# A change to a kernel

A Trainium2 kernel in Tile for eight cores. Each change is traced through the code before it is run; then its result is given, and at the end why.

## The inputs

From the reference program:

~~~python
kernel_name = 'mk_flamingo_gated_d1_seqx_r2_9602ef'
~~~

The reference program's inputs, by name, type and shape, before any split over the cores:

~~~text
x: bfloat16 [4, 1024, 1024]
ctx_1024: bfloat16 [4, 1024, 512]
g_xattn: bfloat16 [1]
g_ffn: bfloat16 [1]
L0_xattn_Wq: bfloat16 [128, 512]
L0_xattn_bq: bfloat16 [128]
L0_xattn_Wk: bfloat16 [128, 512]
L0_xattn_bk: bfloat16 [128]
L0_ffn_W: bfloat16 [1024, 1024]
L0_ffn_b: bfloat16 [1024]
L0_ffn_lora_A: bfloat16 [8, 16, 1024]
L0_ffn_lora_B: bfloat16 [8, 1024, 16]
L0_ffn_gate_w: bfloat16 [8, 1024]
L0_ffn_gate_b: bfloat16 [8]
~~~

## The kernel

This version passes the check below.

~~~python
import concourse.bass as bass
import concourse.tile as tile
from concourse import mybir
from concourse.libnrt import (
    PhysicalAddress,
    get_dma_mask_from_physical,
    logical_to_physical_core_id,
)
from concourse.masks import make_identity
BF = mybir.dt.bfloat16
F32 = mybir.dt.float32
F32R = mybir.dt.float32r
ALU = mybir.AluOpType
ACTF = mybir.ActivationFunctionType
AX = mybir.AxisListType
POOL = mybir.EngineType.Pool
def input_shard_spec():
    bat = ("core_a", "core_b")
    all8 = ("core_a", "core_b", "hbm")
    return {
        "x": (bat, "hbm", None),
        "ctx_1024": (bat, None, None),
        "L0_ffn_W": (all8, None),
        "L0_ffn_lora_A": (all8, None, None),
        "L0_ffn_lora_B": (None, all8, None),
        "L0_ffn_gate_w": (all8, None),
    }
def _bcast(ap, n):
    return ap.rearrange("(o d) -> o d", o=1).to_broadcast([128, n])
def kernel(tc, ins, outs):
    nc = tc.nc
    out = outs[0]
    x, ctx = ins["x"], ins["ctx_1024"]
    FW = 146
    PB = 8 * FW
    PAY = PB + 128
    pieces = [(lt, 512 * j, 512) for lt in range(3) for j in range(2)]
    pieces += [(3, 0, 512), (3, 512, 256), (3, 768, 256)]
    NP = len(pieces)
    with (
        tc.sbuf_pool(name="const", bufs=1) as cp,
        tc.sbuf_pool(name="work", bufs=2) as wp,
        tc.sbuf_pool(name="small", bufs=4) as sp,
        tc.psum_pool(name="pst", bufs=2) as pst,
        tc.psum_pool(name="psm", bufs=2) as psm,
    ):
        KT = cp.tile([128, 1024], F32R, name="KT")
        PT_own = [cp.tile([128, 2, 8, 128], BF, name=f"PT_own{i}") for i in range(2)]
        PT_sib = [cp.tile([128, 2, 8, 128], BF, name=f"PT_sib{i}") for i in range(2)]
        pay = cp.tile([128, PAY], BF, name="pay")
        WT = cp.tile([128, 8, PAY], BF, name="WT")
        ots = [cp.tile([128, pieces[i][2]], BF, name=f"ot{i}") for i in range(NP)]
        recv = [cp.tile([128, 7, pieces[i][2]], BF, name=f"recv{i}") for i in range(NP)]
        nc.scalar.preload_act_table_set("natural_log_exp_and_others")
        ctx_sb = cp.tile([128, 8, 512], BF, name="ctx_sb")
        ctx_v = ctx.rearrange("b (t p) c -> p (b t) c", p=128)
        wqk = cp.tile([128, 2, 512], BF, name="wqk")
        bqk = cp.tile([128, 2], BF, name="bqk")
        gts = cp.tile([128, 2], BF, name="gts")
        x_sb = cp.tile([128, 4, 1024], BF, name="x_sb")
        W_sb = cp.tile([128, 1024], BF, name="W_sb")
        ag = cp.tile([17, 1024], BF, name="ag")
        lb = cp.tile([128, 8, 16], BF, name="lb")
        b_sb = cp.tile([128, 1024], BF, name="b_sb")
        gb_sb = cp.tile([128, 8], BF, name="gb_sb")
        ident = cp.tile([128, 128], BF, name="ident")
        warm = cp.tile([128, 512], BF, name="warm")
        eps = cp.tile([128, 1], F32, name="eps")
        iota8 = cp.tile([128, 8], F32, name="iota8")
        bg = cp.tile([128, 1024], F32, name="bg")
        x1 = [cp.tile([128, 1024], F32, name=f"x1_{i}") for i in range(4)]
        wT = cp.tile([128, 2, 4, 128], BF, name="wT")
        cT = cp.tile([128, 4, 4, 256], BF, name="cT")
        QT = cp.tile([128, 512], F32R, name="QT")
        bqf = cp.tile([128, 2], F32, name="bqf")
        th = cp.tile([128, 2], F32, name="th")
        ng1 = cp.tile([128, 1], F32, name="ng1")
        xT = cp.tile([128, 4, 8, 128], BF, name="xT")
        pay_f = pay[:, 0:PB].rearrange("p (q f) -> p q f", q=8)
        nc.scalar.dma_start(wqk[:, 0], ins["L0_xattn_Wk"][:, :])
        for i in range(4):
            nc.sync.dma_start(ctx_sb[:, 2 * i : 2 * i + 2], ctx_v[:, 2 * i : 2 * i + 2])
        nc.scalar.dma_start(wqk[:, 1], ins["L0_xattn_Wq"][:, :])
        make_identity(nc, ident[:])
        with nc.allow_non_contiguous_dma("bias columns"):
            nc.gpsimd.dma_start(bqk[:, 0:1], ins["L0_xattn_bk"].rearrange("(d o) -> d o", o=1))
            nc.gpsimd.dma_start(bqk[:, 1:2], ins["L0_xattn_bq"].rearrange("(d o) -> d o", o=1))
        nc.gpsimd.dma_start(gts[:, 0:1], _bcast(ins["g_xattn"], 1))
        nc.gpsimd.dma_start(gts[:, 1:2], _bcast(ins["g_ffn"], 1))
        nc.gpsimd.dma_start(lb[:], ins["L0_ffn_lora_B"].rearrange("e o r -> o e r"))
        nc.gpsimd.dma_start(b_sb[:], _bcast(ins["L0_ffn_b"], 1024))
        nc.gpsimd.dma_start(gb_sb[:], _bcast(ins["L0_ffn_gate_b"], 8))
        x_v = x.rearrange("b (t p) c -> p (b t) c", p=128)
        nc.sync.dma_start(x_sb[:, 0:2], x_v[:, 0:2])
        nc.sync.dma_start(W_sb[:], ins["L0_ffn_W"][:, :])
        nc.sync.dma_start(ag[0:16], ins["L0_ffn_lora_A"].rearrange("e r d -> (e r) d"))
        nc.sync.dma_start(ag[16:17], ins["L0_ffn_gate_w"][:, :])
        nc.sync.dma_start(x_sb[:, 2:4], x_v[:, 2:4])
        pid_sp = nc.sync.partition_id()
        nc.vector.memset(warm[:], 0.0)
        nc.vector.memset(eps[:], 1e-5)
        nc.vector.memset(pay_f[:, :, 145:146], 0.0)
        order = {mybir.EngineType.PE, mybir.EngineType.Activation, mybir.EngineType.DVE, POOL, mybir.EngineType.SP}
        with (
            tc.collective(
                replica_groups=[list(range(8))],
                shared_outs=[WT[:]] + [t[:] for t in PT_sib] + [t[:] for t in recv],
                sems=4 + NP,
            ) as cc,
            tc.manual_schedule(engines=order),
        ):
            s_w, s_p0, s_p1, s_l = cc.sems[:4]
            s_out = cc.sems[4:]
            def route(arm, t):
                me = arm.logical % 8
                ph = logical_to_physical_core_id(
                    arm.logical - me + t, arm.node_id_4, trn_type="TRN2"
                )
                pa = PhysicalAddress.from_phys(ph, node_id=arm.node_id_4)
                return pa, get_dma_mask_from_physical(arm.pa.phys, ph)
            def send_sib(dst, src, sem):
                counts = set()
                for arm in tc.SwitchCoreId([POOL]):
                    pa, mask = route(arm, (arm.logical % 8) ^ 1)
                    cc.remote_dma(
                        dst, src, remote_sem=sem, pid=pa.pnc, routing_id=pa.rid, dma_engine_mask=mask
                    )
                    counts.add(mask.bit_count())
                (n,) = counts
                return n
            def send_out(i, src):
                for arm in tc.SwitchCoreId([POOL]):
                    me = arm.logical % 8
                    if me == 0:
                        total = 0
                        for r in range(1, 8):
                            ph = logical_to_physical_core_id(
                                arm.logical + r, arm.node_id_4, trn_type="TRN2"
                            )
                            total += get_dma_mask_from_physical(ph, arm.pa.phys).bit_count()
                        cc.wait_inc(s_out[i], total, acquire=[recv[i][:]])
                    else:
                        pa, mask = route(arm, 0)
                        cc.remote_dma(
                            recv[i][:, me - 1],
                            src,
                            remote_sem=s_out[i],
                            pid=pa.pnc,
                            routing_id=pa.rid,
                            dma_engine_mask=mask,
                            local_sem=s_l,
                        )
                        if i == NP - 1:
                            cc.wait_inc(
                                s_l,
                                NP * mask.bit_count(),
                                acquire_for_writing=[t[:] for t in ots],
                                block_collective=True,
                            )
            h_dve = nc.vector.partition_id() % 2
            h_pe = nc.tensor.partition_id() % 2
            wps = psm.tile([128, 512], F32, name="mm")
            for i in range(6):
                nc.tensor.matmul(wps[:], warm[:, 0:128], warm[:], start=True, stop=True)
            def w_t(j):
                pw = pst.tile([128, 4, 128], BF, name="tp")
                for c in range(4):
                    nc.tensor.transpose(pw[:, c], wqk[:, j, c * 128 : (c + 1) * 128], ident[:])
                nc.vector.tensor_copy(wT[:, j], pw[:])
            def c_t(g):
                for h in range(2):
                    pc = pss.tile([128, 2, 2, 128], BF, name="ct")
                    for t in range(2):
                        for c in range(2):
                            cc_ = (2 * h + c) * 128
                            nc.tensor.transpose(pc[:, c, t], ctx_sb[:, 2 * g + t, cc_ : cc_ + 128], ident[:])
                    src = pc[:].rearrange("p c t n -> p c (t n)")
                    if h == 0:
                        nc.vector.tensor_copy(cT[:, g, 0:2], src)
                    else:
                        nc.scalar.copy(cT[:, g, 2:4], src)
            def proj(pk, j, src, dst, g):
                for c in range(4):
                    nc.tensor.matmul(pk[:], wT[:, j, c], src(c), start=(c == 0), stop=(c == 3))
                d = dst[:, g * 256 : (g + 1) * 256]
                if g % 2 == 0:
                    nc.vector.tensor_scalar(
                        out=d, in0=pk[:], scalar1=bqf[:, j : j + 1], scalar2=None, op0=ALU.add
                    )
                else:
                    nc.scalar.activation(d, pk[:], ACTF.Identity, bias=bqf[:, j : j + 1], scale=1.0)
            def proj_k(g):
                pk = psm.tile([128, 256], F32, name="mm")
                proj(pk, 0, lambda c: cT[:, g, c], KT, g)
            def proj_q(g):
                pk = pst.tile([128, 256], F32, name="tp")
                proj(pk, 1, lambda c: cT[:, bass.ds(h_pe * 2 + g, 1), c], QT, g)
            with tc.psum_pool(name="pss", bufs=4, reuse_waits="tile") as pss:
                w_t(0)
                c_t(0)
                c_t(1)
                nc.vector.tensor_copy(bqf[:], bqk[:])
                w_t(1)
                proj_k(0)
                proj_k(1)
                c_t(2)
                c_t(3)
                proj_k(2)
                proj_k(3)
                proj_q(0)
                proj_q(1)
            nc.scalar.activation(th[:], gts[:], ACTF.Exp, scale=2.0)
            nc.vector.tensor_scalar_add(th[:], th[:], 1.0)
            nc.vector.reciprocal(th[:], th[:])
            nc.vector.tensor_scalar(out=th[:], in0=th[:], scalar1=-2.0, scalar2=1.0, op0=ALU.mult, op1=ALU.add)
            nc.vector.tensor_scalar(out=ng1[:], in0=th[:, 0:1], scalar1=-1.0, scalar2=None, op0=ALU.mult)
            def x_t(j, u):
                pt = psm.tile([128, 2, 4, 128], BF, name="mm")
                for t in range(2):
                    for k in range(4):
                        c0 = 512 * j + 128 * k
                        nc.tensor.transpose(pt[:, t, k], x_sb[:, 2 * u + t, c0 : c0 + 128], ident[:])
                return pt
            def x_e(j, u, pt, eng):
                dst = xT[:, 2 * u : 2 * u + 2, 4 * j : 4 * j + 4]
                if eng == 0:
                    nc.vector.tensor_copy(dst, pt)
                else:
                    nc.scalar.copy(dst, pt)
            def pay_w():
                pwt = pst.tile([128, 8, 128], BF, name="tp")
                for q in range(8):
                    nc.tensor.transpose(pwt[:, q], W_sb[:, q * 128 : (q + 1) * 128], ident[:])
                nc.scalar.activation(pay_f[:, :, 0:128], pwt[:], ACTF.Copy, scale=th[:, 1:2])
            def pay_t():
                pag = pst.tile([128, 8, 18], BF, name="tp")
                for q in range(8):
                    nc.tensor.transpose(pag[:, q, 0:17], ag[:, q * 128 : (q + 1) * 128], ident[0:17, 0:17])
                plb = pst.tile([128, 128], BF, name="tp")
                nc.tensor.transpose(plb[:], lb[:].rearrange("p e r -> p (e r)"), ident[:])
                return pag, plb
            def pay_send(pag, plb):
                nc.vector.tensor_copy(pay_f[:, :, 128:145], pag[:, :, 0:17])
                nc.vector.tensor_scalar(
                    out=pay[:, PB:PAY], in0=plb[:], scalar1=th[:, 1:2], scalar2=None, op0=ALU.mult
                )
                return cc.remote_dma_broadcast_einops(
                    WT[:], pay[:], remote_sem=s_w, repeat="R p f -> S p R f"
                )
            def xm_mm(lt, j, pm, gs=(0, 1)):
                PT = (PT_own, PT_sib)[j]
                for g in gs:
                    for k in range(8):
                        nc.tensor.matmul(
                            pm[:, g * 256 : (g + 1) * 256].rearrange("p (a b) -> p a b", a=2),
                            xT[:, lt, k],
                            PT[g][:, :, k],
                            start=(k == 0),
                            stop=(k == 7),
                        )
            with tc.psum_pool(name="psb", bufs=2, reuse_waits="tile") as psb:
                pes, Ps, dgs, pts = {}, {}, {}, {}
                def e_mm(qt):
                    pe = psb.tile([128, 2, 512], F32, name="big")
                    pes[qt] = pe
                    for j in range(2):
                        nc.tensor.matmul(
                            pe[:, j],
                            QT[:, qt * 128 : (qt + 1) * 128],
                            KT[:, j * 512 : (j + 1) * 512],
                            start=True,
                            stop=True,
                        )
                def soft(qt):
                    pe = pes[qt]
                    nm = sp.tile([128, 1], F32, name="nm")
                    nc.vector.tensor_reduce(out=nm[:], in_=pe[:], axis=AX.XY, op=ALU.max, negate=True)
                    P = wp.tile([128, 1024], BF, name="P")
                    sm = sp.tile([128, 1], F32, name="sm")
                    nc.scalar.activation(
                        P[:], pe[:].rearrange("p a b -> p (a b)"), ACTF.Exp, bias=nm[:], scale=1.0, accum_out=sm[:]
                    )
                    Ps[qt] = P
                    dgs[qt] = sm
                def diag(qt):
                    sc = sp.tile([128, 1], F32, name="sc")
                    nc.vector.reciprocal(sc[:], dgs[qt][:])
                    dg = sp.tile([128, 128], BF, name="dg")
                    nc.vector.tensor_scalar(
                        out=dg[:], in0=ident[:], scalar1=sc[:], scalar2=th[:, 0:1], op0=ALU.mult, op1=ALU.mult
                    )
                    dgs[qt] = dg
                def p_t(qt):
                    for hf in range(2):
                        pt = pst.tile([128, 4, 128], F32, name="tp")
                        pts[qt, hf] = pt
                        for k in range(4):
                            kk = 4 * hf + k
                            nc.tensor.matmul(
                                pt[:, k], Ps[qt][:, kk * 128 : (kk + 1) * 128], dgs[qt][:], start=True, stop=True
                            )
                def p_e(qt, hf, eng):
                    dst = PT_own[qt // 2][:, qt % 2, 4 * hf : 4 * hf + 4]
                    if eng == 0:
                        nc.vector.tensor_copy(dst, pts[qt, hf][:])
                    else:
                        nc.scalar.copy(dst, pts[qt, hf][:])
                x0 = x_t(0, 0)
                e_mm(0)
                e_mm(1)
                pay_w()
                plds = pay_t()
                x_e(0, 0, x0[:], 1)
                soft(0)
                soft(1)
                n_w = pay_send(*plds)
                x0 = x_t(1, 0)
                diag(0)
                e_mm(2)
                p_t(0)
                p_e(0, 0, 1)
                soft(2)
                e_mm(3)
                diag(1)
                p_e(0, 1, 0)
                p_t(1)
                p_e(1, 0, 1)
                p_e(1, 1, 1)
                soft(3)
                n_p = send_sib(PT_sib[0][:], PT_own[0][:], s_p0)
                xu = psb.tile([128, 2, 2, 4, 128], BF, name="big")
                for j in range(2):
                    for t in range(2):
                        for k in range(4):
                            c0 = 512 * j + 128 * k
                            nc.tensor.transpose(xu[:, j, t, k], x_sb[:, 2 + t, c0 : c0 + 128], ident[:])
                diag(2)
                x_e(1, 0, x0[:], 0)
                p_t(2)
                diag(3)
                p_e(2, 0, 0)
                p_e(2, 1, 1)
                p_t(3)
                p_e(3, 0, 1)
                p_e(3, 1, 0)
                send_sib(PT_sib[1][:], PT_own[1][:], s_p1)
                x_e(0, 1, xu[:, 0], 1)
                x_e(1, 1, xu[:, 1], 0)
            nc.gpsimd.iota(
                iota8[:], [[1, 8]], base=0, channel_multiplier=0, allow_small_or_imprecise_dtypes=True
            )
            nc.gpsimd.tensor_scalar(
                out=bg[:], in0=b_sb[:], scalar1=th[:, 1:2], scalar2=0.0, op0=ALU.mult, op1=ALU.add
            )
            cc.wait_inc(s_p0, n_p, acquire=[PT_sib[0][:]])
            cc.wait_inc(s_p1, n_p, acquire=[PT_sib[1][:]])
            cc.wait_inc(s_w, n_w, acquire=[WT[:]])
            def stats(src, tag):
                st = sp.tile([128, 2, 6], F32, name="st" + tag)
                for j in range(2):
                    nc.vector.bn_stats(st[:, j], src[:, 512 * j : 512 * j + 512])
                mv = sp.tile([128, 2], F32, name="mv" + tag)
                nc.vector.bn_aggr(mv[:], st[:].rearrange("p a b -> p (a b)"))
                rs = sp.tile([128, 1], F32, name="rs" + tag)
                nc.scalar.activation(rs[:], mv[:, 1:2], ACTF.Ln, bias=eps[:], scale=1.0)
                nc.scalar.activation(rs[:], rs[:], ACTF.Exp, scale=-0.5)
                return mv, rs
            xrs, xnb, st1, x1bs, X1Ts, pxas, xgTs = {}, {}, {}, {}, {}, {}, {}
            xmv = {}
            def x_stats(lt):
                xmv[lt], xrs[lt] = stats(x_sb[:, lt], "x")
            def xm_ev(lt, j, pm):
                cols = bass.ds(h_dve * 512 if j == 0 else 512 - h_dve * 512, 512)
                nc.vector.scalar_tensor_tensor(
                    out=x1[lt][:, cols], in0=pm[:], scalar=xrs[lt][:], in1=x_sb[:, lt, cols], op0=ALU.mult, op1=ALU.add
                )
            def xm(lt, j):
                pm = psm.tile([128, 512], F32, name="mm")
                xm_mm(lt, j, pm)
                xm_ev(lt, j, pm)
            def ln(lt):
                mv, rs = stats(x1[lt][:], "1")
                nm = sp.tile([128, 1], F32, name="nm1")
                nc.vector.tensor_scalar(out=nm[:], in0=mv[:, 0:1], scalar1=-1.0, scalar2=None, op0=ALU.mult)
                nc.scalar.activation(nm[:], nm[:], ACTF.Copy, scale=rs[:])
                nb = sp.tile([128, 1], F32, name="nb")
                nc.vector.tensor_scalar(
                    out=nb[:], in0=xmv[lt][:, 0:1], scalar1=xrs[lt][:], scalar2=ng1[:], op0=ALU.mult, op1=ALU.mult
                )
                xnb[lt] = nb
                x1n = wp.tile([128, 1024], BF, name="x1n")
                x1b = cp.tile([128, 1024], F32, name=f"x1b{lt}")
                st1[lt] = (x1n, rs, nm)
                x1bs[lt] = x1b
                norm(lt, 0)
            def norm(lt, j):
                x1n, rs, nm = st1[lt]
                cols = slice(512 * j, 512 * j + 512)
                nc.scalar.activation(x1n[:, cols], x1[lt][:, cols], ACTF.Identity, bias=nm[:], scale=rs[:])
            def addb(lt):
                nc.gpsimd.tensor_tensor(out=x1bs[lt][:], in0=x1[lt][:], in1=bg[:], op=ALU.add)
            def x1_t(lt):
                pt = pst.tile([128, 8, 128], BF, name="tp")
                for k in range(8):
                    nc.tensor.transpose(pt[:, k], st1[lt][0][:, k * 128 : (k + 1) * 128], ident[:])
                X1T = wp.tile([128, 8, 128], BF, name="X1T")
                nc.scalar.copy(X1T[:], pt[:])
                X1Ts[lt] = X1T
            def xa(lt):
                pxa = pso.tile([128, 8, 17], F32, name="pxa", bufs=1)
                for k in range(8):
                    nc.tensor.matmul(
                        pxa[:], X1Ts[lt][:, k], WT[:, :, k * FW + 128 : k * FW + 145], start=(k == 0), stop=(k == 7)
                    )
                lg = sp.tile([128, 8], F32, name="lg")
                nc.vector.tensor_tensor(out=lg[:], in0=pxa[:, :, 16], in1=gb_sb[:], op=ALU.add)
                m8 = sp.tile([128, 8], F32, name="m8")
                i8 = sp.tile([128, 8], mybir.dt.uint32, name="i8")
                nc.vector.max_with_indices(m8[:], i8[:], lg[:])
                i2 = sp.tile([128, 2], F32, name="i2")
                nc.vector.tensor_copy(i2[:], i8[:, 0:2])
                e = sp.tile([128, 1], F32, name="e")
                nc.scalar.activation(e[:], m8[:, 0:1], ACTF.Exp, bias=m8[:, 1:2], scale=-1.0)
                gb = sp.tile([128, 8], F32, name="gb")
                nc.vector.tensor_scalar(
                    out=gb[:], in0=iota8[:], scalar1=i2[:, 1:2], scalar2=e[:], op0=ALU.is_equal, op1=ALU.mult
                )
                ga = sp.tile([128, 8], F32, name="ga")
                nc.vector.scalar_tensor_tensor(
                    out=ga[:], in0=iota8[:], scalar=i2[:, 0:1], in1=gb[:], op0=ALU.is_equal, op1=ALU.add
                )
                den = sp.tile([128, 1], F32, name="den")
                nc.vector.tensor_scalar_add(den[:], e[:], 1.0)
                nc.vector.reciprocal(den[:], den[:])
                xg = sp.tile([128, 8, 16], BF, name="xg")
                nc.vector.scalar_tensor_tensor(
                    out=xg[:], in0=pxa[:, :, 0:16], scalar=den[:],
                    in1=ga[:].unsqueeze(2).to_broadcast([128, 8, 16]), op0=ALU.mult, op1=ALU.mult,
                )
                xgTs[lt] = xg
            def xg_t(lt):
                pg = pst.tile([128, 128], BF, name="tp")
                nc.tensor.transpose(pg[:], xgTs[lt][:].rearrange("p e r -> p (e r)"), ident[:])
                xgT = sp.tile([128, 128], BF, name="xgT")
                nc.vector.tensor_copy(xgT[:], pg[:])
                xgTs[lt] = xgT
            pos = {}
            def w_mm(i):
                lt, c0, cw = pieces[i]
                r0, nr = c0 // 128, cw // 128
                po = pso.tile([128, 512], F32, name="po")
                pov = po[:, 0:cw].rearrange("p (a b) -> p a b", a=nr)
                for k in range(8):
                    nc.tensor.matmul(
                        pov, X1Ts[lt][:, k], WT[:, r0 : r0 + nr, k * FW : k * FW + 128], start=(k == 0), stop=False
                    )
                pos[i] = (po, pov)
            def w_out(i):
                lt, c0, cw = pieces[i]
                r0, nr = c0 // 128, cw // 128
                po, pov = pos[i]
                nc.tensor.matmul(pov, xgTs[lt][:], WT[:, r0 : r0 + nr, PB:PAY], start=False, stop=True)
                ot = ots[i]
                nc.vector.scalar_tensor_tensor(
                    out=ot[:], in0=po[:, 0:cw], scalar=xnb[lt][:], in1=x1bs[lt][:, c0 : c0 + cw],
                    op0=ALU.add, op1=ALU.add,
                )
                send_out(i, ot[:])
                ov = out.rearrange("b (h t p) c -> t p (b h) c", h=2, p=128)[lt]
                cols = slice(c0, c0 + cw)
                nc.sync.dma_start(ov[:, 0, cols], ot[:], cond=(pid_sp == 0))
                nc.sync.dma_start(ov[:, 1:8, cols], recv[i][:], cond=(pid_sp == 0))
            with tc.psum_pool(name="pso", bufs=3, reuse_waits="tile") as pso:
                x_stats(0)
                xm(0, 0)
                x_stats(1)
                xm(1, 0)
                x_stats(2)
                xm(2, 0)
                x_stats(3)
                xm(0, 1)
                ln(0)
                norm(0, 1)
                addb(0)
                xm(1, 1)
                ln(1)
                addb(1)
                xm(3, 0)
                x1_t(0)
                norm(1, 1)
                xm(2, 1)
                xa(0)
                w_mm(0)
                ln(2)
                addb(2)
                x1_t(1)
                xg_t(0)
                w_out(0)
                w_mm(1)
                w_out(1)
                xa(1)
                norm(2, 1)
                w_mm(2)
                x1_t(2)
                xg_t(1)
                w_out(2)
                xm(3, 1)
                ln(3)
                addb(3)
                w_mm(3)
                w_out(3)
                xa(2)
                norm(3, 1)
                w_mm(4)
                x1_t(3)
                xg_t(2)
                w_out(4)
                w_mm(5)
                w_out(5)
                xa(3)
                w_mm(6)
                w_mm(7)
                xg_t(3)
                w_out(6)
                w_out(7)
                w_mm(8)
                w_out(8)
~~~

## The check

Each version is built for the chip and then run in the instruction-level simulator with its race detector on. The run must end, and the outputs must be finite and agree with the reference within bounds. A version can fail by a data race, a semaphore race, a deadlock, NaN or inf, wrong values, a read of memory that it has not written, or a refusal by the build. The simulator fills memory that was never written with NaN and refuses most reads of bytes that still belong to an earlier tile. Tile gives a tile its slot at its first write; tiles of one tag take their slots in the order in which the code first writes them, while other ready work may be reordered; a deadlock over slots is found when the kernel is built.

## Change 1, to the kernel above

~~~diff
--- before.py
+++ after.py
@@ -35,7 +35,7 @@
     PB = 8 * FW
     PAY = PB + 128
     pieces = [(lt, 512 * j, 512) for lt in range(3) for j in range(2)]
-    pieces += [(3, 0, 512), (3, 512, 256), (3, 768, 256)]
+    pieces += [(3, 256 * j, 256) for j in range(4)]
     NP = len(pieces)
     with (
         tc.sbuf_pool(name="const", bufs=1) as cp,
@@ -80,11 +80,11 @@
         nc.scalar.dma_start(wqk[:, 0], ins["L0_xattn_Wk"][:, :])
         for i in range(4):
             nc.sync.dma_start(ctx_sb[:, 2 * i : 2 * i + 2], ctx_v[:, 2 * i : 2 * i + 2])
+        with nc.allow_non_contiguous_dma("bias columns"):
+            nc.scalar.dma_start(bqk[:, 0:1], ins["L0_xattn_bk"].rearrange("(d o) -> d o", o=1))
+            nc.scalar.dma_start(bqk[:, 1:2], ins["L0_xattn_bq"].rearrange("(d o) -> d o", o=1))
         nc.scalar.dma_start(wqk[:, 1], ins["L0_xattn_Wq"][:, :])
         make_identity(nc, ident[:])
-        with nc.allow_non_contiguous_dma("bias columns"):
-            nc.gpsimd.dma_start(bqk[:, 0:1], ins["L0_xattn_bk"].rearrange("(d o) -> d o", o=1))
-            nc.gpsimd.dma_start(bqk[:, 1:2], ins["L0_xattn_bq"].rearrange("(d o) -> d o", o=1))
         nc.gpsimd.dma_start(gts[:, 0:1], _bcast(ins["g_xattn"], 1))
         nc.gpsimd.dma_start(gts[:, 1:2], _bcast(ins["g_ffn"], 1))
         nc.gpsimd.dma_start(lb[:], ins["L0_ffn_lora_B"].rearrange("e o r -> o e r"))
@@ -158,10 +158,10 @@
                                 block_collective=True,
                             )
             h_dve = nc.vector.partition_id() % 2
-            h_pe = nc.tensor.partition_id() % 2
             wps = psm.tile([128, 512], F32, name="mm")
             for i in range(6):
                 nc.tensor.matmul(wps[:], warm[:, 0:128], warm[:], start=True, stop=True)
+            h_pe = nc.tensor.partition_id() % 2
             def w_t(j):
                 pw = pst.tile([128, 4, 128], BF, name="tp")
                 for c in range(4):
@@ -228,10 +228,10 @@
                 else:
                     nc.scalar.copy(dst, pt)
             def pay_w():
-                pwt = pst.tile([128, 8, 128], BF, name="tp")
+                pwt = psm.tile([128, 8, 128], BF, name="mm")
                 for q in range(8):
                     nc.tensor.transpose(pwt[:, q], W_sb[:, q * 128 : (q + 1) * 128], ident[:])
-                nc.scalar.activation(pay_f[:, :, 0:128], pwt[:], ACTF.Copy, scale=th[:, 1:2])
+                return pwt
             def pay_t():
                 pag = pst.tile([128, 8, 18], BF, name="tp")
                 for q in range(8):
@@ -239,11 +239,12 @@
                 plb = pst.tile([128, 128], BF, name="tp")
                 nc.tensor.transpose(plb[:], lb[:].rearrange("p e r -> p (e r)"), ident[:])
                 return pag, plb
-            def pay_send(pag, plb):
-                nc.vector.tensor_copy(pay_f[:, :, 128:145], pag[:, :, 0:17])
+            def pay_send(pwt, pag, plb):
                 nc.vector.tensor_scalar(
-                    out=pay[:, PB:PAY], in0=plb[:], scalar1=th[:, 1:2], scalar2=None, op0=ALU.mult
-                )
+                    out=pay_f[:, :, 0:128], in0=pwt[:], scalar1=th[:, 1:2], scalar2=None, op0=ALU.mult
+                )
+                nc.scalar.copy(pay_f[:, :, 128:145], pag[:, :, 0:17])
+                nc.scalar.activation(pay[:, PB:PAY], plb[:], ACTF.Copy, scale=th[:, 1:2])
                 return cc.remote_dma_broadcast_einops(
                     WT[:], pay[:], remote_sem=s_w, repeat="R p f -> S p R f"
                 )
@@ -306,19 +307,19 @@
                     else:
                         nc.scalar.copy(dst, pts[qt, hf][:])
                 x0 = x_t(0, 0)
+                x_e(0, 0, x0[:], 1)
                 e_mm(0)
                 e_mm(1)
-                pay_w()
+                pwt = pay_w()
                 plds = pay_t()
-                x_e(0, 0, x0[:], 1)
                 soft(0)
                 soft(1)
-                n_w = pay_send(*plds)
                 x0 = x_t(1, 0)
                 diag(0)
                 e_mm(2)
                 p_t(0)
                 p_e(0, 0, 1)
+                n_w = pay_send(pwt, *plds)
                 soft(2)
                 e_mm(3)
                 diag(1)
@@ -369,6 +370,18 @@
             xmv = {}
             def x_stats(lt):
                 xmv[lt], xrs[lt] = stats(x_sb[:, lt], "x")
+            def x_stats_act(lt):
+                mv = sp.tile([128, 2], F32, name="mva")
+                scr = wp.tile([128, 1024], BF, name="x1n")
+                nc.scalar.activation(scr[:], x_sb[:, lt], ACTF.Copy, scale=-1.0 / 1024, accum_out=mv[:, 1:2])
+                ss = sp.tile([128, 1], F32, name="ss")
+                scr = wp.tile([128, 1024], BF, name="x1n")
+                nc.scalar.activation(scr[:], x_sb[:, lt], ACTF.Square, bias=mv[:, 1:2], scale=1.0, accum_out=ss[:])
+                rs = sp.tile([128, 1], F32, name="rsa")
+                nc.scalar.activation(rs[:], ss[:], ACTF.Ln, bias=eps[:], scale=1.0 / 1024)
+                nc.scalar.activation(rs[:], rs[:], ACTF.Exp, scale=-0.5)
+                nc.scalar.activation(mv[:, 0:1], mv[:, 1:2], ACTF.Copy, scale=-1.0)
+                xmv[lt], xrs[lt] = mv, rs
             def xm_ev(lt, j, pm):
                 cols = bass.ds(h_dve * 512 if j == 0 else 512 - h_dve * 512, 512)
                 nc.vector.scalar_tensor_tensor(
@@ -445,16 +458,17 @@
                 nc.vector.tensor_copy(xgT[:], pg[:])
                 xgTs[lt] = xgT
             pos = {}
-            def w_mm(i):
+            def w_mm(i, ks=range(8)):
                 lt, c0, cw = pieces[i]
                 r0, nr = c0 // 128, cw // 128
-                po = pso.tile([128, 512], F32, name="po")
-                pov = po[:, 0:cw].rearrange("p (a b) -> p a b", a=nr)
-                for k in range(8):
+                if ks[0] == 0:
+                    po = pso.tile([128, 512], F32, name="po")
+                    pos[i] = (po, po[:, 0:cw].rearrange("p (a b) -> p a b", a=nr))
+                for k in ks:
                     nc.tensor.matmul(
-                        pov, X1Ts[lt][:, k], WT[:, r0 : r0 + nr, k * FW : k * FW + 128], start=(k == 0), stop=False
+                        pos[i][1], X1Ts[lt][:, k], WT[:, r0 : r0 + nr, k * FW : k * FW + 128],
+                        start=(k == 0), stop=False,
                     )
-                pos[i] = (po, pov)
             def w_out(i):
                 lt, c0, cw = pieces[i]
                 r0, nr = c0 // 128, cw // 128
@@ -472,56 +486,60 @@
                 nc.sync.dma_start(ov[:, 1:8, cols], recv[i][:], cond=(pid_sp == 0))
             with tc.psum_pool(name="pso", bufs=3, reuse_waits="tile") as pso:
                 x_stats(0)
+                x_stats(1)
+                x_stats_act(2)
+                x_stats_act(3)
                 xm(0, 0)
-                x_stats(1)
                 xm(1, 0)
-                x_stats(2)
                 xm(2, 0)
-                x_stats(3)
                 xm(0, 1)
                 ln(0)
                 norm(0, 1)
                 addb(0)
+                xm(3, 0)
                 xm(1, 1)
                 ln(1)
                 addb(1)
-                xm(3, 0)
                 x1_t(0)
                 norm(1, 1)
                 xm(2, 1)
                 xa(0)
                 w_mm(0)
+                xg_t(0)
+                x1_t(1)
                 ln(2)
                 addb(2)
-                x1_t(1)
-                xg_t(0)
                 w_out(0)
+                norm(2, 1)
                 w_mm(1)
                 w_out(1)
                 xa(1)
-                norm(2, 1)
                 w_mm(2)
                 x1_t(2)
+                w_mm(3, range(0, 2))
                 xg_t(1)
                 w_out(2)
                 xm(3, 1)
                 ln(3)
                 addb(3)
-                w_mm(3)
+                w_mm(3, range(2, 8))
                 w_out(3)
                 xa(2)
                 norm(3, 1)
                 w_mm(4)
                 x1_t(3)
+                w_mm(5, range(0, 3))
                 xg_t(2)
                 w_out(4)
-                w_mm(5)
+                xa(3)
+                w_mm(5, range(3, 8))
                 w_out(5)
-                xa(3)
                 w_mm(6)
-                w_mm(7)
                 xg_t(3)
                 w_out(6)
+                w_mm(7)
                 w_out(7)
                 w_mm(8)
                 w_out(8)
+                w_mm(9)
+                w_out(9)
~~~

### Trace

1. The hunks in order.
 - `pieces`: row tile 3 becomes four pieces of 256 columns. NP goes from 9 to 10, and `ots`, `recv` and `sems=4 + NP` follow.
 - The `bqk` loads move from the gpsimd queue to the scalar queue.
 - `h_pe` is read after the warm-up matmuls.
 - `pay_w`: `pwt` moves from pool `pst`, tag "tp", to `psm`, tag "mm", and its evacuation leaves the function.
 - `pay_send` now evacuates `pwt` on VectorE, and `pag` and `plb` on ScalarE.
 - Attention sequence: `x_e(0, 0, ...)` is earlier, and `pay_send` is after `p_t(0)` and `p_e(0, 0, 1)`.
 - `x_stats_act` is new: tags "mva", "ss", "rsa", and scratch under "x1n".
 - `w_mm` takes a range `ks`.
 - The final sequence is reordered, with `w_mm(9)` and `w_out(9)` added.

2. Pieces. The new entries are (3,0,256), (3,256,256), (3,512,256), (3,768,256), which cover 0..1023 once. The total columns of `ots` and `recv` stay the same, so SBUF does not grow by them. `s_out = cc.sems[4:]` has ten entries for i = 0..9. The sender's last wait is `NP * mask.bit_count()` at `i == NP - 1`, which is 10 sends at i = 9, and `w_out(9)` is the last call. The counts agree.

3. `bqk` on the scalar queue. These are plain copies without a cast, which the DMA page allows on ScalarE's queue. The reader is `nc.vector.tensor_copy(bqf[:], bqk[:])`, a tracked dependency on a named tile. `h_pe` is first used in `proj_q`, well after its new place. Both close.

4. Is `pwt` legal in "mm"? [128, 8, 128] bf16 is 2048 bytes per partition, one bank. First writes in "mm" around it are: `x_t(0,0)`, `pwt`, then `x_t(1,0)`. With two slots, `x_t(1,0)` takes the slot of the first tile, whose only reader `x_e(0, 0, x0[:], 1)` now stands earlier in the text and waits only for its transposes. `pwt` stays held until `pay_send`. The next "mm" tile after `x_t(1,0)` is in `xm(0, 0)`, far later. This tag does not block.

5. New operands of `pay_send`. VectorE reads `pwt` in PSUM with a `[128,1]` scalar `th[:, 1:2]` and writes bf16 in SBUF. ScalarE copies `pag[:, :, 0:17]` and scales `plb`. PSUM is readable by both engines. Column 145 is still zeroed by the memset, so all of `pay` is written before the broadcast. Legal, and fully written.

6. What happens to tag "tp" now that `pay_send` is later? `pst` has `bufs=2`. Every tile of that pool is named "tp", so all share two slots. PSUM leaves no further room: pst takes 2 banks, psm 2, psb 2 tiles of [128, 2, 512] F32, that is 4 banks, eight in all. The first writes in "tp" are, in order: the tiles of `w_t` and `proj_q`, then `pag`, then `plb`, then the `pt` of `p_t(0)` with hf = 0, then that with hf = 1. So `pag` and `plb` hold both slots, and pt(0,0) needs the slot of `pag`, pt(0,1) that of `plb`.

7. Who frees `pag`? Its only reader is `nc.scalar.copy(pay_f[:, :, 128:145], pag[:, :, 0:17])`, inside `pay_send`. The only reader of `plb` is `nc.scalar.activation(pay[:, PB:PAY], plb[:], ...)`, right after it. Both run on ScalarE. The text order is now `p_t(0)`, `p_e(0, 0, 1)`, `n_w = pay_send(pwt, *plds)`, `soft(2)`.

8. `p_e(0, 0, 1)` has eng = 1, so it is `nc.scalar.copy(dst, pts[0, 0][:])`, on ScalarE too, and it stands ahead of `pay_send`. It reads pt(0,0). The waits then are:
 - ScalarE, at `p_e(0,0,1)`, waits for TensorE's matmuls into pt(0,0).
 - TensorE, at the first matmul of `p_t(0)`, waits for the slot of `pag`.
 - The slot of `pag` waits for ScalarE's copy of `pag`, which is behind `p_e(0,0,1)` on ScalarE.
 
 This is a cycle of two engines with no third party that could break it.

9. May ScalarE run the copy of `pag` before `p_e(0,0,1)`? The region is under `tc.manual_schedule(engines=order)`, and `order` names PE, Activation, DVE, POOL and SP. By its name and argument each of these engines keeps the order in which the code writes its instructions. The queue itself cannot cure it: the Trainium skill's PSUM page says ScalarE's queue is strict FIFO. In the passing code `pay_send(*plds)` came before `p_t(0)`, so both slots were free by then. The three "tp" tiles of that version also worked in order, since `pwt` was read inside `pay_w`.

10. Could a different slot serve pt(0,0)? The previous "tp" tiles, two from `proj_q`, were the ones whose slots `pag` and `plb` took, so nothing is free. A slot cannot be given early either, because the release of `pag` depends on all its accessors, the later copy included. The cycle stands.

11. `x_stats_act`, briefly. The Copy with scale -1/1024 accumulates -mean into `mv[:, 1:2]`; Square with that bias accumulates the sum of squared deviations; Ln takes scale 1/1024 with `eps`, then Exp with -0.5. `mv[:, 0:1]` becomes +mean. The values are right. The "x1n" scratch tiles precede those of `ln` and have no later reader.

12. The split `w_mm`. For i = 3, `range(0, 2)` creates the tile with start at k = 0, and `range(2, 8)` continues in `pos[3]`. Between them only tiles in other banks are written. For i = 5, `xa(3)` intervenes and writes `pxa`, a separate bank. `X1T` with two slots: `x1_t(3)` comes after `w_mm(3, range(2, 8))`, the last use of `X1Ts[1]`. `x1_t(2)` comes after `w_mm(1)`, the last use of `X1Ts[0]`. These close.

13. Weighing. The slot cycle of steps 6 to 10 holds for any timing, since it needs only the order of three ScalarE and TensorE instructions. No fault in another class was found. Slot cycles are found when the kernel is built, so the forecast is that the build reports a deadlock over tag "tp". The remaining doubt is only how strictly `manual_schedule` keeps ScalarE's order.

Verdict before the run: it deadlocks (chance of passing: 5 in 100).

### Result

The version deadlocked.

~~~text
concourse.bass_interp.DeadlockException: Deadlock detected!
Tile tp_377 (needed by I-378, InstMatmult from kernel.py::300) is waiting for a slot of tag 'tp' (without tag= or offset=, a tile's tag is its name) of pool 'pst' (bufs=2); all of that tag's slots are held by tp_340, tp_349.
If the tiles on a line above must be live at the same time, raise bufs= for their tag or give some of them another tag.
Core 0, ins I-379, InstMatmult from kernel.py::300 deadlocked waiting for instruction I-378, InstMatmult from kernel.py::300 to start in instruction I-379
Core 0, ins I-380, InstMatmult from kernel.py::300 deadlocked waiting for instruction I-379, InstMatmult from kernel.py::300 to start in instruction I-380
Core 0, ins I-384, InstMatmult from kernel.py::300 deadlocked waiting for instruction I-383, InstMatmult from kernels/tile_own_d
~~~

## Trying a fix

Steps 6 to 10 found this fault: `tp_377` is `pt` of `p_t(0)` with hf = 0, and the holders `tp_340` and `tp_349` are `pag` and `plb`. The repair must put their ScalarE reads ahead of `p_e(0, 0, 1)`; calling `pay_send` before `p_t(0)` does so.

~~~diff
--- before.py
+++ after.py
@@ -318,7 +318,7 @@
                 diag(0)
                 e_mm(2)
+                n_w = pay_send(pwt, *plds)
                 p_t(0)
                 p_e(0, 0, 1)
-                n_w = pay_send(pwt, *plds)
                 soft(2)
                 e_mm(3)
~~~

Both "tp" slots are now released by ScalarE reads that wait only for finished transposes and `th`, so `p_t(0)` can start. `pwt` is read before the next "mm" tile of `xm(0, 0)`, and the SBUF and PSUM totals stay. The remaining risk is a fault in the reordered tail that the deadlock hid; the slots of "x1n", "X1T", "po" and "pxa" there are all released by earlier text. That risk is small. Chance of passing: 88 in 100.

The patched version passed the check.

The run confirms that reading `pag` and `plb` ahead of `p_t(0)` cures the deadlock, and that no fault the check detects stood behind it; the patched version was not run on a chip. "wait only for finished transposes" is too narrow: in ScalarE's order the reads also follow the Exp of `soft(0)` and `soft(1)`. Given up is `p_e(0, 0, 1)` ahead of the payload reads. `pay_send` between `p_t(0)` and `p_e(0, 0, 1)` would likely do too (not run). "must" was too strict: `p_e(0, 0, 0)`, which puts that copy on VectorE, would likely break the cycle as well, with `pay_send` left after it (not run).

## Why change 1 failed

The rule is a tag's slot count, from the code and the message: a tile waits until an earlier holder's accessors are done, and `tc.manual_schedule(engines=order)` keeps ScalarE's written order. Before the change `pay_send` stood ahead of `p_t(0)`, so both slots were read and released in time.

On a chip. The build stops while the instructions are being ordered, so no program exists and nothing reaches a chip.

The trace in hindsight. The forecast was right. Steps 6 to 8 decided it. Step 9 rested on a guess, "By its name and argument each of these engines keeps the order"; the deadlock bears it out for ScalarE here, which settles the doubt left in step 13. The message names two holders, as step 6 counted, and one waiter, the first of the two tiles that step 6 has waiting. The other checks, such as `x_stats_act` and the split `w_mm`, were not reached by the failing run; the patched version keeps those lines and passed.

To carry over. When a PSUM evacuation is moved later under a kept order, list the tag's tiles in first-write order against `bufs`, and check that no read that frees a held slot waits, through an engine's order or through data, for the tile that needs the slot. In the case here the new tile's consumer stands ahead of that read on the same engine.
